# Gated windowed cross-attention with mask, followed by top-8 routed expert biases

A Trainium2 kernel in Tile, and a series of changes to it. Each change is traced through the code, then its result is given.

The kernel walks 32 chunks of 512 columns (8 batches, `NCH` = 4) as half-chunk groups `g`. Each group of the loop runs scores, maxima, exponentials and division for its own windows, while it transposes group `g - 1`, weighs the values of group `g - 2`, prepares half of the queries and keys of chunk `nxt` and, where `g` is odd, normalizes chunk `nxt + 1`. TensorE writes eight PSUM banks (four `sc`, two `tr`, two `mm`); ScalarE does exponentials and most copies out, VectorE reductions and biases, and GpSimdE the block sums and divisions. Tiles of one tag share the `bufs` slots of their pool or tag, and the order of the code under `tc.manual_schedule()`, with waits generated from the tile accesses, orders writers and readers. Later stages add the attention to `xr` in place, choose experts once per batch, and store the scaled result.

## The inputs

The reference program's inputs, by name, type and shape:

~~~text
x: float32 [8, 512, 2048]
ctx_4096: float32 [8, 512, 2048]
mask_Bx1x4096_ff1: float32 [8, 1, 2048]
g_xattn: float32 [1]
g_ffn: float32 [1]
L0_xattn_Wq: float32 [256, 512]
L0_xattn_bq: float32 [256]
L0_xattn_Wk: float32 [256, 512]
L0_xattn_bk: float32 [256]
L0_xattn_Wv: float32 [256, 512]
L0_xattn_bv: float32 [256]
L0_xattn_Wo: float32 [512, 256]
L0_xattn_bo: float32 [512]
L0_ffn_router_weight: float32 [64, 2048]
L0_ffn_router_bias: float32 [64]
L0_ffn_expert_bias: float32 [64, 2048]
~~~

## The kernel

This version passes the check below.

~~~python
import math
from contextlib import ExitStack
import concourse.bass as bass
import concourse.tile as tile
from concourse import mybir
from concourse.masks import make_identity
from concourse._compat import with_exitstack
F32 = mybir.dt.float32
BF16 = mybir.dt.bfloat16
AF = mybir.ActivationFunctionType
ALU = mybir.AluOpType
AX = mybir.AxisListType
PSUM = bass.MemoryType.PSUM
P = 128
EPS = 1e-5
NEG = -1e9
def bf16_terms(value, n):
    import ml_dtypes
    terms = []
    for _ in range(n):
        t = float(ml_dtypes.bfloat16(value))
        terms.append(t)
        value -= t
    assert value == 0.0
    return terms
@with_exitstack
def flamingo_gated_kernel(
    ctx: ExitStack,
    tc: tile.TileContext,
    x: bass.AP,
    c: bass.AP,
    masks: bass.AP,
    g_xattn: bass.AP,
    g_ffn: bass.AP,
    wqT: bass.AP,
    bq: bass.AP,
    wkT: bass.AP,
    bk: bass.AP,
    wvT: bass.AP,
    bv: bass.AP,
    woT: bass.AP,
    bo: bass.AP,
    rwT: bass.AP,
    rb: bass.AP,
    eb: bass.AP,
    out: bass.AP,
):
    nc = tc.nc
    B, D, S = x.shape
    DK = wqT.shape[1]
    E = eb.shape[0]
    H = 8
    DH = DK // H
    W = P
    NM = D // P
    NE = DK // P
    HR = P // DH
    CW = 512
    NCH = S // CW
    NPP = 2
    HW = NPP * W
    NH = CW // HW
    NK = S // P
    KC = CW // P
    NC = B * NCH
    NG = NC * NH
    SPB = NCH * NH
    SW = 512
    scale = 1.0 / math.sqrt(DH)
    const = ctx.enter_context(tc.tile_pool(name="const", bufs=1))
    work = ctx.enter_context(tc.tile_pool(name="work", bufs=2))
    small = ctx.enter_context(tc.tile_pool(name="small", bufs=2))
    ps_sc = ctx.enter_context(tc.tile_pool(name="ps_sc", bufs=1, space=PSUM))
    ps_tr = ctx.enter_context(tc.tile_pool(name="ps_tr", bufs=2, space=PSUM))
    ps_mm = ctx.enter_context(tc.tile_pool(name="ps_mm", bufs=2, space=PSUM))
    ctx.enter_context(tc.manual_schedule())
    def columns(ch):
        return slice((ch % NCH) * CW, (ch % NCH + 1) * CW)
    def rows_of(t, b, cs):
        return t[b, :, cs].rearrange("(m p) s -> p m s", p=P)
    raw, xn, cxs, mks, xr = {}, {}, {}, {}, {}
    def load_raw(b, i):
        m, j = i // (S // SW), i % (S // SW)
        t = work.tile([P, SW], F32, tag="raw", name=f"raw_{b}_{i}")
        nc.sync.dma_start(t, x[b, m * P : (m + 1) * P, j * SW : (j + 1) * SW])
        raw[b, i] = t
    def load_xn(ch):
        t = work.tile([P, NM, CW], F32, tag="xn", name=f"xn_{ch}")
        nc.sync.dma_start(t, rows_of(x, ch // NCH, columns(ch)))
        xn[ch] = t
    def load_cx(ch, h, queue=nc.sync):
        t = work.tile([P, NM, HW], F32, tag="cx", name=f"cx_{ch}_{h}")
        s0 = (ch % NCH) * CW + h * HW
        queue.dma_start(t, rows_of(c, ch // NCH, slice(s0, s0 + HW)))
        cxs[ch, h] = t
    def load_mask(ch):
        t = work.tile([P, CW], F32, tag="mk", name=f"mk_{ch}", bufs=4)
        nc.sync.dma_start(t, masks[ch // NCH, :, columns(ch)].to_broadcast([P, CW]))
        mks[ch] = t
    def load_xr(ch, queue=nc.sync):
        t = work.tile([P, NM, CW], F32, tag="xr", name=f"xr_{ch}", bufs=6)
        queue.dma_start(t, rows_of(x, ch // NCH, columns(ch)))
        xr[ch] = t
    wv_sb = const.tile([P, NM, DK], F32, name="wv_sb")
    wq_sb = const.tile([P, NM, DK], F32, name="wq_sb")
    wk_sb = const.tile([P, NM, DK], F32, name="wk_sb")
    wo_sb = const.tile([P, NE, D], F32, name="wo_sb")
    rw_sb = const.tile([P, NK, E], F32, name="rw_sb")
    eb_sb = const.tile([2 * E, S], F32, name="eb_sb")
    bv_sb = const.tile([P, DK], F32, name="bv_sb")
    rb_sb = const.tile([P, E], F32, name="rb_sb")
    bq_sb = const.tile([P, NE], F32, name="bq_sb")
    bk_sb = const.tile([P, NE], F32, name="bk_sb")
    bo_sb = const.tile([P, NM], F32, name="bo_sb")
    gates = const.tile([P, 2], F32, name="gates")
    nc.scalar.dma_start(bv_sb, bv.partition_broadcast(P))
    nc.sync.dma_start(wv_sb, wvT.rearrange("(m p) e -> p m e", p=P))
    load_cx(0, 0, nc.scalar)
    load_xr(0)
    load_xr(1, nc.scalar)
    load_cx(0, 1)
    load_xr(2)
    load_xr(3, nc.scalar)
    nc.sync.dma_start(wq_sb, wqT.rearrange("(m p) e -> p m e", p=P))
    nc.scalar.dma_start(wk_sb, wkT.rearrange("(m p) e -> p m e", p=P))
    load_mask(0)
    with nc.allow_non_contiguous_dma(reason="short bias vectors onto partitions"):
        nc.scalar.dma_start(bq_sb, bq.rearrange("(t p) -> p t", p=P))
        nc.scalar.dma_start(bk_sb, bk.rearrange("(t p) -> p t", p=P))
        nc.scalar.dma_start(bo_sb, bo.rearrange("(t p) -> p t", p=P))
    nc.scalar.dma_start(gates[:, 0:1], g_xattn.partition_broadcast(P))
    nc.scalar.dma_start(gates[:, 1:2], g_ffn.partition_broadcast(P))
    nc.scalar.dma_start(rb_sb, rb.partition_broadcast(P))
    def load_later_weights():
        nc.sync.dma_start(wo_sb, woT.rearrange("(t p) d -> p t d", p=P))
        nc.sync.dma_start(rw_sb, rwT.rearrange("(k p) e -> p k e", p=P))
        for i in range(2):
            nc.sync.dma_start(eb_sb[i * E : (i + 1) * E, :], eb)
    ident = const.tile([P, P], F32, name="ident")
    make_identity(nc, ident)
    ident2 = const.tile([P, E], F32, name="ident2")
    for i in range(2):
        nc.vector.tensor_copy(
            ident2[i * E : (i + 1) * E, :], ident[i * E : (i + 1) * E, i * E : (i + 1) * E]
        )
    ones = const.tile([P, P], F32, name="ones")
    nc.vector.memset(ones, 1.0)
    negw = const.tile([P, P], BF16, name="negw")
    nc.vector.memset(negw, 0.0)
    terms = bf16_terms(NEG, 3)
    for r in range(HR):
        for i in reversed(range(3)):
            nc.vector.memset(negw[r * DH : r * DH + i + 1, :], terms[i])
    d1, d2 = slice(0, NM // 2), slice(NM // 2, NM)
    ws = [const.tile([P, NM // 2, DK], F32, name=f"ws{i}") for i in (1, 2, 4)]
    ws1, ws2, ws4 = ws
    w11, w12, w21, w22 = wk_sb[:, d1, :], wk_sb[:, d2, :], wq_sb[:, d1, :], wq_sb[:, d2, :]
    def weight_sums():
        nc.gpsimd.tensor_tensor(ws1, w21, w22, ALU.add)
        nc.gpsimd.tensor_tensor(ws2, ws1, w11, ALU.subtract)
        nc.gpsimd.tensor_tensor(ws4, w12, ws2, ALU.subtract)
    def weight_sums_in_place():
        nc.vector.tensor_tensor(w21, w11, w21, ALU.subtract)
        nc.vector.tensor_scalar(w22, w22, -1.0, None, ALU.mult)
    half = const.tile([P, NM], F32, name="half")
    nc.vector.memset(half, -0.5)
    tgates = const.tile([P, 2], F32, name="tgates")
    rwsum = const.tile([P, E], F32, name="rwsum")
    def prepare():
        nc.scalar.activation(tgates, gates, AF.Tanh)
        nc.vector.tensor_scalar_mul(bo_sb, bo_sb, tgates[:, 0:1])
        nc.gpsimd.tensor_scalar_mul(wo_sb, wo_sb, tgates[:, 0:1])
        nc.gpsimd.tensor_scalar_mul(eb_sb, eb_sb, tgates[:, 1:2])
        pr = ps_tr.tile([P, E], F32, tag="tr", name="pr")
        for k in range(NK):
            nc.tensor.matmul(pr, ones, rw_sb[:, k, :], start=(k == 0), stop=(k == NK - 1))
        nc.scalar.copy(rwsum, pr)
    st1, ln1, st2, lns, nmrs = {}, {}, {}, {}, {}
    def aggregate(st, n, name):
        mv = small.tile([P, NM, 2], F32, tag="mv", name=f"mv{name}", bufs=4)
        for m in range(NM):
            nc.vector.bn_aggr(mv[:, m, :], st[:, m, :n, :])
        v = small.tile([P, NM], F32, tag="var", name=f"v{name}")
        nc.vector.tensor_scalar(v, mv[:, :, 1], EPS, None, ALU.add)
        r = small.tile([P, NM], F32, tag="rstd", name=f"rs{name}", bufs=4)
        nc.gpsimd.tensor_tensor(r, v, half, ALU.pow)
        lns[name] = mv, v, r
    def refine(name):
        mv, v, r = lns.pop(name)
        y = small.tile([P, NM], F32, tag="newton", name=f"y{name}")
        nc.vector.tensor_tensor(y, r, r, ALU.mult)
        nc.vector.tensor_tensor(y, y, v, ALU.mult)
        nc.vector.tensor_scalar(y, y, -0.5, 1.5, ALU.mult, ALU.add)
        nc.vector.tensor_tensor(r, r, y, ALU.mult)
        nmean = small.tile([P, NM], F32, tag="nmean", name=f"nmean{name}", bufs=4)
        nc.vector.tensor_scalar(nmean, mv[:, :, 0], -1.0, None, ALU.mult)
        return nmean, r
    def statistics(b, m, piece, x_):
        if b not in st1:
            st1[b] = small.tile([P, NM, S // 512, 6], F32, tag="st1", name=f"st1_{b}")
        nc.vector.bn_stats(st1[b][:, m, piece, :], x_)
    def stats_x(b, i):
        per = S // SW
        m, j = i // per, i % per
        t = raw.pop((b, i))
        for k in range(SW // 512):
            statistics(b, m, j * (SW // 512) + k, t[:, k * 512 : (k + 1) * 512])
    def norm(ch, engines=None):
        nmean, rs = ln1[ch // NCH]
        if ch // NCH not in nmrs:
            nmr = small.tile([P, NM], F32, tag="nmr", name=f"nmr_{ch}")
            nc.vector.tensor_tensor(nmr, nmean, rs, ALU.mult)
            nmrs[ch // NCH] = nmr
        source = xn.get(ch)
        if source is None:
            source = xr[ch]
            xn[ch] = work.tile([P, NM, CW], F32, tag="xn", name=f"xn_{ch}")
        for m in range(NM):
            e = engines[m] if engines else nc.scalar
            if e is nc.scalar:
                e.activation(
                    xn[ch][:, m, :], source[:, m, :], AF.Identity,
                    bias=nmrs[ch // NCH][:, m : m + 1], scale=rs[:, m : m + 1],
                )
                continue
            e.tensor_scalar(
                xn[ch][:, m, :], source[:, m, :], nmean[:, m : m + 1], rs[:, m : m + 1],
                ALU.add, ALU.mult,
            )
    xts = {}
    c1, c2 = slice(0, CW // 2), slice(CW // 2, CW)
    def sums_of_x(ch, k):
        b11, b12 = xn[ch][:, d1, c1], xn[ch][:, d1, c2]
        b21, b22 = xn[ch][:, d2, c1], xn[ch][:, d2, c2]
        if k == 0:
            xts[ch] = work.tile([P, 3, NM // 2, CW // 2], F32, tag="xt", name=f"xt_{ch}", bufs=1)
        t2, t3, t4 = (xts[ch][:, i, :, :] for i in range(3))
        if k == 0:
            nc.gpsimd.tensor_tensor(t3, b22, b12, ALU.subtract)
        elif k == 1:
            nc.gpsimd.tensor_tensor(t2, t3, b11, ALU.add)
        else:
            nc.gpsimd.tensor_tensor(b12, b12, b11, ALU.subtract)
            nc.gpsimd.tensor_tensor(t4, t2, b21, ALU.subtract)
    qss, kss, vTs, m01s, mnegs = {}, {}, {}, {}, {}
    def mask(ch):
        m01 = work.tile([P, CW], F32, tag="m01", name=f"m01_{ch}", bufs=1)
        nc.vector.tensor_scalar(m01, mks[ch], 0.0, scale, ALU.is_gt, ALU.mult)
        mneg = work.tile([P, CW], BF16, tag="mneg", name=f"mneg_{ch}")
        nc.vector.tensor_scalar(mneg, m01, 0.0, None, ALU.is_equal)
        m01s[ch], mnegs[ch] = m01, mneg
        qss[ch] = work.tile([P, NE, CW], F32, tag="qs", name=f"qs_{ch}")
        kss[ch] = work.tile([P, NE, CW], F32, tag="ks", name=f"ks_{ch}")
    late = []
    def product(shape, name, r=None):
        if late:
            late.append(late.pop(0))
            r = late[0]
        if r is not None:
            return ps_sc.tile(shape, F32, tag=f"sc{r}", name=name)
        return ps_mm.tile(shape, F32, tag="mm", name=name)
    def projected(w_sb, ch, e, name):
        pt = product([P, CW], f"{name}_{ch}_{e}")
        for m in range(NM):
            nc.tensor.matmul(
                pt, w_sb[:, m, e * P : (e + 1) * P], xn[ch][:, m, :],
                start=(m == 0), stop=(m == NM - 1),
            )
        return pt
    def queries(ch, e):
        pq = projected(wq_sb, ch, e, "pq")
        nc.vector.tensor_scalar(qss[ch][:, e, :], pq, bq_sb[:, e : e + 1], None, ALU.add)
    def keys(ch, e):
        pk = projected(wk_sb, ch, e, "pk")
        nc.vector.scalar_tensor_tensor(
            kss[ch][:, e, :], pk, bk_sb[:, e : e + 1], m01s[ch], ALU.add, ALU.mult
        )
    def queries_and_keys(ch, e, between):
        es = slice(e * P, (e + 1) * P)
        x_, t_ = xn[ch], xts[ch]
        q, k = qss[ch][:, e, :], kss[ch][:, e, :]
        bq_, bk_, m01 = bq_sb[:, e : e + 1], bk_sb[:, e : e + 1], m01s[ch]
        s1, s5, u2, u4 = (
            work.tile([P, CW // 2], F32, tag=t, name=f"{t}_{ch}_{e}", bufs=1)
            for t in ("s1", "s5", "u2", "u4")
        )
        banks = [product([P, 2, CW // 2], f"qk_{ch}_{e}_0")]
        def block(i, w_, xb):
            out_ = banks[i // 2][:, i % 2, :]
            for j in range(NM // 2):
                nc.tensor.matmul(
                    out_, w_[:, j, es], xb[:, j, :], start=(j == 0), stop=(j == NM // 2 - 1)
                )
            return out_
        p1 = block(0, w11, x_[:, d1, c1])
        p6 = block(1, ws2, t_[:, 0, :, :])
        nc.vector.tensor_copy(s1, p1)
        nc.vector.tensor_tensor(u2, p6, s1, ALU.add)
        banks.append(product([P, 2, CW // 2], f"qk_{ch}_{e}_1"))
        p2 = block(2, w12, x_[:, d2, c1])
        p5 = block(3, ws1, x_[:, d1, c2])
        nc.vector.scalar_tensor_tensor(k[:, c1], p2, bk_, s1, ALU.add, ALU.add)
        nc.vector.tensor_copy(s5, p5)
        nc.gpsimd.tensor_tensor(u4, u2, s5, ALU.add)
        between(0)
        banks.append(product([P, 2, CW // 2], f"qk_{ch}_{e}_2"))
        p7 = block(4, w21, t_[:, 1, :, :])
        p3 = block(5, ws4, x_[:, d2, c2])
        u3 = work.tile([P, CW // 2], F32, tag="s1", name=f"u3_{ch}_{e}", bufs=1)
        nc.vector.scalar_tensor_tensor(u3, p7, bq_, u2, ALU.add, ALU.add)
        nc.gpsimd.tensor_tensor(q[:, c2], u3, s5, ALU.add)
        nc.vector.scalar_tensor_tensor(k[:, c2], p3, bk_, u4, ALU.add, ALU.add)
        between(1)
        banks.append(product([P, 2, CW // 2], f"qk_{ch}_{e}_3"))
        p4 = block(6, w22, t_[:, 2, :, :])
        nc.vector.tensor_tensor(q[:, c1], p4, u3, ALU.add)
        nc.vector.tensor_tensor(k, k, m01, ALU.mult)
    pvs = {}
    def values(ch, h, i, r=None):
        if i == 0:
            pvs[ch, h] = product([P, NPP, DK], f"pv_{ch}_{h}", r)
        cx, pv = cxs[ch, h], pvs[ch, h]
        for m in range(NM):
            nc.tensor.matmul(
                pv[:, i, :], cx[:, m, i * W : (i + 1) * W], wv_sb[:, m, :],
                start=(m == 0), stop=(m == NM - 1),
            )
    def values_out(ch, h):
        pv = pvs.pop((ch, h))
        del cxs[ch, h]
        vT = work.tile([P, NPP, DK], F32, tag="vT", name=f"vT_{ch}_{h}", bufs=4)
        nc.vector.tensor_tensor(vT, pv, bv_sb[:, None, :].to_broadcast([P, NPP, DK]), ALU.add)
        vTs[ch, h] = vT
    pairs = {}
    def scores(g):
        ch, h = g // NH, g % NH
        sc = [ps_sc.tile([P, NPP, NE, W], F32, tag=f"sc{r}", name=f"sc_{g}_{r}") for r in range(HR)]
        rows = [slice(r * DH, (r + 1) * DH) for r in range(HR)]
        bias = mnegs[ch][:, h * HW : (h + 1) * HW].rearrange("p (a w) -> p a w", w=W)
        for r in range(HR):
            nc.tensor.matmul(
                sc[r], negw[rows[r], :],
                bias[rows[r], :, None, :].to_broadcast([DH, NPP, NE, W]),
                start=True, stop=False,
            )
        for i in range(NPP):
            ws = slice(h * HW + i * W, h * HW + (i + 1) * W)
            for e in range(NE):
                for r in range(HR):
                    nc.tensor.matmul(
                        sc[r][:, i, e, :], qss[ch][rows[r], e, ws], kss[ch][rows[r], e, ws],
                        start=False, stop=(i == NPP - 1 and e == NE - 1),
                    )
        nmx = small.tile([P, HR, NPP, NE], F32, tag="nmx", name=f"nmx_{g}")
        at = [work.tile([P, H, W], F32, tag="at", name=f"at_{g}_{i}", bufs=4) for i in range(NPP)]
        rsum = small.tile([P, NPP, H], F32, tag="rsum", name=f"rsum_{g}")
        pairs[g] = {"sc": sc, "nmx": nmx, "at": at, "rsum": rsum, "atT": {}}
    def maxima(g, rs):
        p = pairs[g]
        for r in rs:
            nc.vector.tensor_reduce(p["nmx"][:, r, :, :], p["sc"][r], AX.X, ALU.max, negate=True)
    def exps(g, q):
        p = pairs[g]
        i = q // 2
        for r in (2 * (q % 2), 2 * (q % 2) + 1):
            for e in range(NE):
                h = e * HR + r
                nc.scalar.activation(
                    p["at"][i][:, h, :], p["sc"][r][:, i, e, :], AF.Exp,
                    bias=p["nmx"][:, r, i, e : e + 1], accum_out=p["rsum"][:, i, h : h + 1],
                )
    def divide(g, i, engine=None):
        p = pairs[g]
        rs = p["rsum"][:, i, :]
        nc.vector.reciprocal(rs, rs)
        (engine or nc.gpsimd).tensor_tensor(
            p["at"][i], p["at"][i], rs[:, :, None].to_broadcast([P, H, W]), ALU.mult
        )
    os_ = {}
    def turn(g, k):
        p = pairs[g]
        i, e = k // NE, k % NE
        if e == 0:
            p["atT"][i] = work.tile([P, H, W], F32, tag="atT", name=f"atT_{g}_{i}")
        pt = ps_tr.tile([P, HR, W], F32, tag="tr", name=f"pt_{g}_{k}")
        for r in range(HR):
            nc.tensor.transpose(pt[:, r, :], p["at"][i][:, e * HR + r, :], ident)
        p["pt"] = pt
    def turned(g, k):
        p = pairs[g]
        i, e = k // NE, k % NE
        nc.scalar.copy(p["atT"][i][:, e * HR : (e + 1) * HR, :], p.pop("pt"))
    def weigh(g):
        p = pairs[g]
        ch, hf = g // NH, g % NH
        if late:
            pa = product([P, NE, NPP, W], f"pa_{g}")
        else:
            pa = ps_tr.tile([P, NE, NPP, W], F32, tag="tr", name=f"pa_{g}")
        for i in range(NPP):
            for h in range(H):
                e, r = h // HR, h % HR
                nc.tensor.matmul(
                    pa[r * DH : (r + 1) * DH, e, i, :], vTs[ch, hf][:, i, h * DH : (h + 1) * DH],
                    p["atT"][i][:, h, :], start=True, stop=True,
                )
        p["pa"] = pa
    def weighed(g):
        ch, hf = g // NH, g % NH
        if hf == 0:
            os_[ch] = work.tile([P, NE, CW], F32, tag="o", name=f"o_{ch}")
        nc.scalar.copy(
            os_[ch][:, :, hf * HW : (hf + 1) * HW],
            pairs[g]["pa"].rearrange("p e i w -> p e (i w)"),
        )
        del pairs[g], vTs[ch, hf]
    x1T, lgT, pos, pls = {}, {}, {}, {}
    whole = slice(0, CW)
    halves = [slice(i * HW, (i + 1) * HW) for i in range(NH)]
    def gelu(ch, cs=whole):
        o = os_[ch][:, :, cs]
        nc.scalar.activation(o, o, AF.Gelu)
    def attend(ch, m, cs=whole, r=None):
        po = product([P, CW], f"po_{ch}_{m}_{cs.start}", r)
        for e in range(NE):
            nc.tensor.matmul(
                po[:, cs], wo_sb[:, e, m * P : (m + 1) * P], os_[ch][:, e, cs],
                start=(e == 0), stop=(e == NE - 1),
            )
        xc = xr[ch][:, m, cs]
        t = work.tile([P, CW], F32, tag="x1T", name=f"t_{ch}_{m}_{cs.start}", bufs=4)
        nc.vector.scalar_tensor_tensor(
            t[:, cs], po[:, cs], bo_sb[:, m : m + 1], mks[ch][:, cs], ALU.add, ALU.mult
        )
        nc.gpsimd.tensor_tensor(xc, t[:, cs], xc, ALU.add)
    st2n = {}
    def statistics2(ch, m, cs=whole):
        b = ch // NCH
        if b not in st2:
            st2[b] = small.tile([P, NM, NCH + 1, 6], F32, tag="st2", name=f"st2_{b}")
        n = st2n.get((b, m), 0)
        st2n[b, m] = n + 1
        nc.vector.bn_stats(st2[b][:, m, n, :], xr[ch][:, m, cs])
    def turn_x(ch, k):
        px = ps_tr.tile([P, NM, P], F32, tag="tr", name=f"px_{ch}_{k}")
        for m in range(NM):
            nc.tensor.transpose(px[:, m, :], xr[ch][:, m, k * P : (k + 1) * P], ident)
        t = work.tile([P, NM, P], F32, tag="x1T", name=f"x1T_{ch}_{k}", bufs=4)
        nc.scalar.copy(t, px)
        x1T[ch, k] = t
    def logits(ch):
        pl = product([P, D], f"pl_{ch}")
        for k in range(KC):
            rows = slice((k % 2) * E, (k % 2 + 1) * E)
            nc.tensor.matmul(
                pl[rows, :], rw_sb[:, (ch % NCH) * KC + k, :],
                x1T.pop((ch, k)).rearrange("p m d -> p (m d)"),
                start=(k < 2), stop=(k >= KC - 2),
            )
        pls[ch] = pl
    def logits_out(ch):
        b = ch // NCH
        pl = pls.pop(ch)
        if ch % NCH == 0:
            lgT[b] = work.tile([P, D], F32, tag="lgT", name=f"lgT_{b}", bufs=1)
            nc.vector.tensor_copy(lgT[b], pl)
        else:
            nc.vector.tensor_tensor(lgT[b], pl, lgT[b], ALU.add)
    experts = {}
    def gather(b):
        pg = ps_tr.tile([P, NM, E], F32, tag="tr", name=f"pg_{b}")
        t = lgT.pop(b)
        for m in range(NM):
            nc.tensor.matmul(
                pg[:, m, :], t[:, m * P : (m + 1) * P], ident2, start=True, stop=True
            )
        lg = small.tile([P, NM, E], F32, tag="lg", name=f"lg_{b}", bufs=1)
        nc.scalar.copy(lg, pg)
        experts[b]["lg"] = lg
    def choose(b):
        t = experts[b]
        lg, rs, nmean = t["lg"], t["rs"], t["nmean"]
        for m in range(NM):
            nc.vector.scalar_tensor_tensor(
                lg[:, m, :], rwsum, nmean[:, m : m + 1], lg[:, m, :], ALU.mult, ALU.add
            )
        for m in range(NM):
            nc.vector.scalar_tensor_tensor(
                lg[:, m, :], lg[:, m, :], rs[:, m : m + 1], rb_sb, ALU.mult, ALU.add
            )
        nm = small.tile([P, NM], F32, tag="nm", name=f"nm_{b}")
        nc.vector.tensor_reduce(nm, lg, AX.X, ALU.max, negate=True)
        es = small.tile([P, NM], F32, tag="es", name=f"es_{b}")
        t.update(es=es, nm=nm)
    def choose_exps(b):
        t = experts[b]
        lg, es, nm = t["lg"], t["es"], t["nm"]
        for m in range(NM):
            nc.scalar.activation(
                lg[:, m, :], lg[:, m, :], AF.Exp, bias=nm[:, m : m + 1],
                accum_out=es[:, m : m + 1],
            )
    def select(b):
        t = experts[b]
        lg, es = t["lg"], t["es"]
        nc.vector.reciprocal(es, es)
        nc.vector.tensor_tensor(lg, lg, es[:, :, None].to_broadcast([P, NM, E]), ALU.mult)
        top = small.tile([P, NM, 8], F32, tag="top", name=f"top_{b}")
        rest = small.tile([P, NM, E], F32, tag="rest", name=f"rest_{b}", bufs=1)
        for m in range(NM):
            nc.vector.max(top[:, m, :], lg[:, m, :])
        for m in range(NM):
            nc.vector.match_replace(rest[:, m, :], top[:, m, :], lg[:, m, :], 0.0)
        nc.vector.tensor_tensor(rest, lg, rest, ALU.subtract)
        a = small.tile([P, NM], F32, tag="xa", name=f"xa_{b}")
        d = small.tile([P, NM], F32, tag="xd", name=f"xd_{b}")
        nc.vector.tensor_reduce(a, top, AX.X, ALU.add)
        nc.vector.tensor_tensor(a, a, t["rs"], ALU.mult)
        nc.vector.tensor_scalar_mul(a, a, tgates[:, 1:2])
        nc.vector.tensor_tensor(d, a, t["nmean"], ALU.mult)
        nc.vector.tensor_scalar(a, a, 1.0, None, ALU.add)
        t.update(a=a, d=d, rest=rest)
    def turn_weights(b):
        t = experts[b]
        rest = t.pop("rest")
        wT = small.tile([P, NM // 2, P], F32, tag="wT", name=f"wT_{b}", bufs=1)
        pw = product([P, NM // 2, P], f"pw_{b}", None if late else 1)
        for mp in range(NM // 2):
            nc.tensor.transpose(
                pw[:, mp, :], rest[:, 2 * mp : 2 * mp + 2, :].rearrange("p m e -> p (m e)"), ident
            )
        nc.scalar.copy(wT, pw)
        t["wT"] = wT
    def scale_x(b, k, on_act=False):
        t = experts[b]
        j, mp = k // 2, k % 2
        for m in (2 * mp, 2 * mp + 1):
            xc = xr[b * NCH + j][:, m, :]
            a, d = t["a"][:, m : m + 1], t["d"][:, m : m + 1]
            if on_act:
                nc.scalar.activation(xc, xc, AF.Identity, bias=d, scale=a)
            else:
                nc.gpsimd.tensor_scalar(xc, xc, a, d, ALU.mult, ALU.add)
    def mix(b, k):
        t = experts[b]
        j, mp = k // 2, k % 2
        ch, js = b * NCH + j, slice(j * CW, (j + 1) * CW)
        pb = []
        for i in range(2):
            rows = slice(i * E, (i + 1) * E)
            pt = product([P, CW], f"pb_{b}_{k}_{i}")
            nc.tensor.matmul(pt, t["wT"][rows, mp, :], eb_sb[rows, js], start=True, stop=True)
            pb.append(pt)
        for i in range(2):
            xc = xr[ch][:, 2 * mp + i, :]
            nc.vector.tensor_tensor(xc, pb[i], xc, ALU.add)
        nc.sync.dma_start(
            rows_of(out, b, columns(ch))[:, 2 * mp : 2 * mp + 2, :],
            xr[ch][:, 2 * mp : 2 * mp + 2, :],
        )
        if mp == 1:
            del xr[ch]
    def whole_values(ch, h):
        for i in range(NPP):
            values(ch, h, i)
        values_out(ch, h)
    def piece_of_first(j):
        for m in range(NM):
            statistics(0, m, j, xr[j][:, m, :])
    for i in range(NPP):
        values(0, 0, i)
    load_cx(1, 0)
    piece_of_first(0)
    values_out(0, 0)
    piece_of_first(1)
    for i in range(NPP):
        values(0, 1, i)
    load_cx(1, 1)
    load_later_weights()
    piece_of_first(2)
    values_out(0, 1)
    piece_of_first(3)
    aggregate(st1.pop(0), S // 512, "1_0")
    mask(0)
    ln1[0] = refine("1_0")
    norm(0, [nc.vector, nc.gpsimd] * 2)
    for i in range(NPP):
        values(1, 0, i)
    values_out(1, 0)
    weight_sums()
    for e in range(NE):
        queries(0, e)
    weight_sums_in_place()
    norm(1, [nc.gpsimd] * 4)
    sums_of_x(1, 0)
    for e in range(NE):
        keys(0, e)
    sums_of_x(1, 1)
    sums_of_x(1, 2)
    whole_values(1, 1)
    nc.scalar.activation(tgates, gates, AF.Tanh)
    nc.vector.tensor_scalar_mul(bo_sb, bo_sb, tgates[:, 0:1])
    load_mask(1)
    NPIECE = NM * S // SW
    queue = [(b, i) for b in range(1, B) for i in range(NPIECE)]
    for i in range(2):
        load_raw(*queue.pop(0))
    def router_sums():
        pr = ps_tr.tile([P, E], F32, tag="tr", name="pr")
        for k in range(NK):
            nc.tensor.matmul(pr, ones, rw_sb[:, k, :], start=(k == 0), stop=(k == NK - 1))
        nc.scalar.copy(rwsum, pr)
    LAG = 12
    PER = NPIECE // SPB
    last = NC - 1
    pieces_left = [(b, i) for b in range(1, B) for i in range(NPIECE)]
    for g in range(NG - NH):
        ch, h = g // NH, g % NH
        even = h == 0
        nxt = ch + 1
        g1 = g - 1 if g >= 1 else None
        g2 = g - 2 if g >= 2 else None
        n_pieces = [2, 4, 4, 3, 3][g] if g < 5 else PER
        pieces = [pieces_left.pop(0) for _ in range(n_pieces) if pieces_left]
        mb, mk = (g - LAG) // SPB, (g - LAG) % SPB
        steps = [mk] if mb >= 0 else []
        xch = ch - 2 if even and ch >= 2 else None
        lch = ch - 2 if not even and ch >= 2 else None
        pch = ch - 1 if not even and ch >= 1 else None
        vals = [] if nxt in (1, last) else [(nxt, h)]
        b4 = ch // NCH - 1
        fin = g % SPB if b4 >= 0 else None
        def turn_(k):
            if g1 is not None:
                turn(g1, k)
                turned(g1, k)
        def turn_x_(k):
            if xch is not None:
                turn_x(xch, k)
        if even:
            if nxt > 1:
                load_cx(nxt, 1)
            if nxt < last and nxt + 1 >= NCH:
                load_xn(nxt + 1)
        elif nxt < last:
            load_cx(nxt + 1, 0)
        if even and NCH <= ch - 1:
            load_xr(ch - 1)
        scores(g)
        if g2 is not None:
            weigh(g2)
            weighed(g2)
        maxima(g, (0, 1))
        maxima(g, (2, 3))
        exps(g, 0)
        if even:
            if xch is not None:
                for m in (2, 3):
                    attend(xch, m)
                del os_[xch], mks[xch]
            exps(g, 1)
            mask(nxt)
            turn_(0)
            turn_(1)
            exps(g, 2)
            exps(g, 3)
            if fin != 4:
                for k in steps:
                    scale_x(mb, k)
            divide(g, 0)
            if g == 0:
                load_mask(2)
        else:
            if lch is not None:
                logits(lch)
                logits_out(lch)
            turn_(0)
            if fin == 5 and b4 + 2 < B:
                aggregate(st1.pop(b4 + 2), S // 512, f"1_{b4 + 2}")
            if g == 5:
                aggregate(st1.pop(1), S // 512, "1_1")
            for k in steps:
                scale_x(mb, k)
            if pch is not None:
                gelu(pch)
        def between(i):
            if even:
                turn_x_(i)
            elif i == 0:
                turn_(1)
                exps(g, 1)
                if fin == 3:
                    gather(b4)
            else:
                exps(g, 2)
                turn_(2)
                if pch is not None and nxt < last:
                    load_mask(nxt + 1)
        queries_and_keys(nxt, h, between)
        if not even:
            exps(g, 3)
            divide(g, 0)
        if fin == 5 and b4 + 2 < B:
            ln1[b4 + 2] = refine(f"1_{b4 + 2}")
        if g == 5:
            ln1[1] = refine("1_1")
        if fin == 3:
            choose(b4)
        if not even and nxt < last:
            norm(nxt + 1)
            sums_of_x(nxt + 1, 0)
        divide(g, 1)
        if fin == 4:
            select(b4)
        if even and xch is not None:
            for m in range(NM):
                statistics2(xch, m)
        def stats():
            for b, i in pieces:
                stats_x(b, i)
                if queue:
                    load_raw(*queue.pop(0))
        if fin != 4:
            stats()
        if fin == 2:
            aggregate(st2.pop(b4), NCH, f"2_{b4}")
        if even:
            turn_x_(2)
            for c_, h_ in vals:
                values(c_, h_, 0, 0)
                turn_(2)
                values(c_, h_, 1)
            if not vals:
                turn_(2)
            for c_, h_ in vals:
                values_out(c_, h_)
            if fin == 4:
                stats()
            turn_x_(3)
            if fin == 4:
                turn_weights(b4)
            turn_(3)
            if fin == 4:
                for k in steps:
                    scale_x(mb, k)
            if fin == 2:
                nmean, rs = refine(f"2_{b4}")
                experts[b4] = {"nmean": nmean, "rs": rs}
        else:
            turn_(3)
            if fin == 3:
                choose_exps(b4)
            for c_, h_ in vals:
                values(c_, h_, 0, 0)
                values(c_, h_, 1)
                values_out(c_, h_)
            if pch is not None:
                for m in (0, 1):
                    attend(pch, m, r=m + 1)
            if nxt < last:
                sums_of_x(nxt + 1, 1)
                sums_of_x(nxt + 1, 2)
        if g == 1:
            router_sums()
            nc.gpsimd.tensor_scalar_mul(wo_sb, wo_sb, tgates[:, 0:1])
        if g == 3:
            nc.gpsimd.tensor_scalar_mul(eb_sb, eb_sb, tgates[:, 1:2])
        for k in steps:
            mix(mb, k)
    z, b, h0 = last, B - 1, NG - NH
    load_xr(z - 1)
    scores(h0)
    weigh(h0 - 2)
    weighed(h0 - 2)
    maxima(h0, (0, 1))
    maxima(h0, (2, 3))
    exps(h0, 0)
    for m in (2, 3):
        attend(z - 2, m)
    for k in (2, 3):
        scale_x(b - 1, k)
    exps(h0, 1)
    divide(h0, 0)
    turn(h0 - 1, 0)
    turned(h0 - 1, 0)
    values(z, 0, 0)
    turn(h0 - 1, 1)
    turned(h0 - 1, 1)
    values(z, 0, 1)
    values_out(z, 0)
    exps(h0, 2)
    exps(h0, 3)
    divide(h0, 1)
    turn_x(z - 2, 0)
    values(z, 1, 0)
    turn_x(z - 2, 1)
    values(z, 1, 1)
    values_out(z, 1)
    for m in range(NM):
        statistics2(z - 2, m)
    turn(h0 - 1, 2)
    turned(h0 - 1, 2)
    turn_x(z - 2, 2)
    mix(b - 1, 2)
    turn(h0 - 1, 3)
    turned(h0 - 1, 3)
    turn_x(z - 2, 3)
    mix(b - 1, 3)
    load_xr(z)
    g = h0 + 1
    scores(g)
    weigh(g - 2)
    weighed(g - 2)
    maxima(g, (0, 1))
    maxima(g, (2, 3))
    logits(z - 2)
    logits_out(z - 2)
    exps(g, 0)
    for k in (0, 1):
        turn(g - 1, k)
        turned(g - 1, k)
    exps(g, 1)
    divide(g, 0)
    for k in (2, 3):
        turn(g - 1, k)
        turned(g - 1, k)
    exps(g, 2)
    for k in (4, 5, 6, 7):
        scale_x(b - 1, k)
    mix(b - 1, 4)
    weigh(g - 1)
    weighed(g - 1)
    exps(g, 3)
    divide(g, 1)
    for k in (0, 1):
        turn(g, k)
        turned(g, k)
    gelu(z - 1)
    mix(b - 1, 5)
    for k in (2, 3):
        turn(g, k)
        turned(g, k)
    late += [0, 1, 2, 3, None, None]
    weigh(g)
    weighed(g)
    gelu(z)
    mix(b - 1, 6)
    for m in range(NM):
        attend(z - 1, m)
    mix(b - 1, 7)
    for k in range(KC):
        attend(z, k)
        turn_x(z - 1, k)
    spare = small.tile([P, 1], F32, name="spare")
    nc.scalar.activation(spare, half[:, 0:1], AF.Exp)
    logits(z - 1)
    logits_out(z - 1)
    for m in range(NM):
        statistics2(z - 1, m)
        statistics2(z, m)
    for k in range(KC):
        turn_x(z, k)
    aggregate(st2.pop(b), NCH, f"2_{b}")
    logits(z)
    logits_out(z)
    nmean, rs = refine(f"2_{b}")
    experts[b] = {"nmean": nmean, "rs": rs}
    gather(b)
    choose(b)
    choose_exps(b)
    select(b)
    turn_weights(b)
    for k in range(2 * NCH):
        scale_x(b, k, k % 2 == 0)
    for k in range(2 * NCH):
        mix(b, k)
_TRANSPOSED = ["L0_xattn_Wq", "L0_xattn_Wk", "L0_xattn_Wv", "L0_xattn_Wo", "L0_ffn_router_weight"]
_INS = [
    "x", "ctx_4096", "mask_Bx1x4096_ff1", "g_xattn", "g_ffn",
    "L0_xattn_Wq", "L0_xattn_bq", "L0_xattn_Wk", "L0_xattn_bk", "L0_xattn_Wv", "L0_xattn_bv",
    "L0_xattn_Wo", "L0_xattn_bo",
    "L0_ffn_router_weight", "L0_ffn_router_bias", "L0_ffn_expert_bias",
]
_OUT = ((8, 512, 2048), "float32")
def kernel(**inputs):
    import numpy as np
    import concourse.bacc as bacc
    from concourse.bass_utils import run_bass_kernel_spmd
    nc = bacc.Bacc("TRN2", target_bir_lowering=False, num_devices=1)
    arrays, args = {}, []
    for name in _INS:
        a = np.asarray(inputs[name])
        a = np.ascontiguousarray(a.T if name in _TRANSPOSED else a)
        arrays[f"in_{name}"] = a
        args.append(
            nc.dram_tensor(f"in_{name}", a.shape, mybir.dt.from_np(a.dtype), kind="ExternalInput").ap()
        )
    shape, dtype = _OUT
    res = nc.dram_tensor(
        "out_dram", shape, mybir.dt.from_np(np.dtype(dtype)), kind="ExternalOutput"
    ).ap()
    with tile.TileContext(nc) as tc:
        flamingo_gated_kernel(tc, *args, res)
    r = run_bass_kernel_spmd(nc, [arrays], core_ids=[0])
    return r.results[0]["out_dram"]
~~~

## The check

Each version is built for the chip and then run in the instruction-level simulator with its race detector on. The run must end, and the outputs must be finite and agree with the reference within bounds. A version can fail by a data race (a PSUM bank conflict among them), a semaphore race, a deadlock, NaN or inf, wrong values, a read of memory that it has not written, or a refusal by the build. The simulator fills memory that was never written with NaN and refuses most reads of bytes that still belong to an earlier tile. Tile gives a tile its slot at its first write; tiles of one tag take their slots in the order in which the code first writes them, while other ready work may be reordered; a deadlock over slots is found when the kernel is built.

## Change 1, to the kernel above

~~~diff
--- before.py
+++ after.py
@@ -205,7 +205,7 @@
         t = raw.pop((b, i))
         for k in range(SW // 512):
             statistics(b, m, j * (SW // 512) + k, t[:, k * 512 : (k + 1) * 512])
-    def norm(ch, engines=None):
+    def norm(ch, ms=range(NM), engines=None):
         nmean, rs = ln1[ch // NCH]
         if ch // NCH not in nmrs:
             nmr = small.tile([P, NM], F32, tag="nmr", name=f"nmr_{ch}")
@@ -215,7 +215,7 @@
         if source is None:
             source = xr[ch]
             xn[ch] = work.tile([P, NM, CW], F32, tag="xn", name=f"xn_{ch}")
-        for m in range(NM):
+        for m in ms:
             e = engines[m] if engines else nc.scalar
             if e is nc.scalar:
                 e.activation(
@@ -583,7 +583,7 @@
     aggregate(st1.pop(0), S // 512, "1_0")
     mask(0)
     ln1[0] = refine("1_0")
-    norm(0, [nc.vector, nc.gpsimd] * 2)
+    norm(0, engines=[nc.vector, nc.gpsimd] * 2)
     for i in range(NPP):
         values(1, 0, i)
     values_out(1, 0)
@@ -591,7 +591,7 @@
     for e in range(NE):
         queries(0, e)
     weight_sums_in_place()
-    norm(1, [nc.gpsimd] * 4)
+    norm(1, engines=[nc.gpsimd] * 4)
     sums_of_x(1, 0)
     for e in range(NE):
         keys(0, e)
@@ -706,10 +706,11 @@
             ln1[1] = refine("1_1")
         if fin == 3:
             choose(b4)
+        divide(g, 1)
         if not even and nxt < last:
-            norm(nxt + 1)
+            if (nxt + 1) % NCH == 0:
+                norm(nxt + 1)
             sums_of_x(nxt + 1, 0)
-        divide(g, 1)
         if fin == 4:
             select(b4)
         if even and xch is not None:
@@ -732,6 +733,8 @@
                 values(c_, h_, 1)
             if not vals:
                 turn_(2)
+            if nxt < last and (nxt + 1) % NCH:
+                norm(nxt + 1, (0, 1))
             for c_, h_ in vals:
                 values_out(c_, h_)
             if fin == 4:
@@ -740,6 +743,8 @@
             if fin == 4:
                 turn_weights(b4)
             turn_(3)
+            if nxt < last and (nxt + 1) % NCH:
+                norm(nxt + 1, (2, 3))
             if fin == 4:
                 for k in steps:
                     scale_x(mb, k)
~~~

The change gives `norm` a parameter `ms`, splits it for most chunks into calls on blocks (0, 1) and (2, 3) in the even group, and moves `divide(g, 1)` ahead of the odd group's `norm`. Two things are to be checked: whether `xn[nxt + 1]` finds its slot's last readers already issued, and whether the second call's `source` holds written, unnormalized data for every chunk.

`work` has `bufs=2`, so tag `xn` has two slots. The head first writes `xn_0`, then `xn_1`, so the tile of chunk 2 takes the slot of `xn_0`. The readers of `xn_0` are the matmuls of `queries(0, e)` and `keys(0, e)`, all written before the loop. Chunk 3 takes the slot of `xn_1` in group 2, after `queries_and_keys(nxt, h, between)` read it last in group 1. Both slots come free.

In group 0, `nxt + 1` is 2, and `load_xn` is skipped because 2 is below `NCH` = 4. The call `norm(nxt + 1, (0, 1))` gets None from `xn.get(ch)`, takes `xr[2]` as source and stores a new tile in `xn[2]`. ScalarE writes its blocks 0 and 1.

The call `norm(nxt + 1, (2, 3))` runs `source = xn.get(ch)` again and now receives that new tile. Its activation for `m` = 2 reads `source[:, m, :]`. The writes to the tile so far cover blocks 0 and 1, so block 2 is unwritten and its bytes still belong to `xn_0`.

Verdict: it reads memory that it has not written, or goes out of bounds.

Result: the version read memory that it had not written, or went out of bounds.

~~~text
RuntimeError: Attempt to read data for sbuf tensor xn_2_387 (id: 75) accessed memory that's potentially conflicting with
  - xn_0_213 (line 217, id: 50)
~~~

## Change 2, to the kernel above

~~~diff
--- before.py
+++ after.py
@@ -205,17 +205,16 @@
         t = raw.pop((b, i))
         for k in range(SW // 512):
             statistics(b, m, j * (SW // 512) + k, t[:, k * 512 : (k + 1) * 512])
-    def norm(ch, engines=None):
+    def norm(ch, ms=range(NM), engines=None):
         nmean, rs = ln1[ch // NCH]
         if ch // NCH not in nmrs:
             nmr = small.tile([P, NM], F32, tag="nmr", name=f"nmr_{ch}")
             nc.vector.tensor_tensor(nmr, nmean, rs, ALU.mult)
             nmrs[ch // NCH] = nmr
-        source = xn.get(ch)
-        if source is None:
-            source = xr[ch]
+        source = xr[ch] if ch < NCH else xn[ch]
+        if ch not in xn:
             xn[ch] = work.tile([P, NM, CW], F32, tag="xn", name=f"xn_{ch}")
-        for m in range(NM):
+        for m in ms:
             e = engines[m] if engines else nc.scalar
             if e is nc.scalar:
                 e.activation(
@@ -583,7 +582,7 @@
     aggregate(st1.pop(0), S // 512, "1_0")
     mask(0)
     ln1[0] = refine("1_0")
-    norm(0, [nc.vector, nc.gpsimd] * 2)
+    norm(0, engines=[nc.vector, nc.gpsimd] * 2)
     for i in range(NPP):
         values(1, 0, i)
     values_out(1, 0)
@@ -591,7 +590,7 @@
     for e in range(NE):
         queries(0, e)
     weight_sums_in_place()
-    norm(1, [nc.gpsimd] * 4)
+    norm(1, engines=[nc.gpsimd] * 4)
     sums_of_x(1, 0)
     for e in range(NE):
         keys(0, e)
@@ -681,35 +680,32 @@
                 aggregate(st1.pop(1), S // 512, "1_1")
             for k in steps:
                 scale_x(mb, k)
-            if pch is not None:
-                gelu(pch)
+            divide(g, 0)
         def between(i):
             if even:
                 turn_x_(i)
             elif i == 0:
                 turn_(1)
-                exps(g, 1)
                 if fin == 3:
                     gather(b4)
+                if pch is not None:
+                    gelu(pch)
             else:
-                exps(g, 2)
                 turn_(2)
                 if pch is not None and nxt < last:
                     load_mask(nxt + 1)
         queries_and_keys(nxt, h, between)
-        if not even:
-            exps(g, 3)
-            divide(g, 0)
         if fin == 5 and b4 + 2 < B:
             ln1[b4 + 2] = refine(f"1_{b4 + 2}")
         if g == 5:
             ln1[1] = refine("1_1")
         if fin == 3:
             choose(b4)
+        divide(g, 1)
         if not even and nxt < last:
-            norm(nxt + 1)
+            if (nxt + 1) % NCH == 0:
+                norm(nxt + 1)
             sums_of_x(nxt + 1, 0)
-        divide(g, 1)
         if fin == 4:
             select(b4)
         if even and xch is not None:
@@ -732,6 +728,8 @@
                 values(c_, h_, 1)
             if not vals:
                 turn_(2)
+            if nxt < last and (nxt + 1) % NCH:
+                norm(nxt + 1, (0, 1))
             for c_, h_ in vals:
                 values_out(c_, h_)
             if fin == 4:
@@ -740,6 +738,8 @@
             if fin == 4:
                 turn_weights(b4)
             turn_(3)
+            if nxt < last and (nxt + 1) % NCH:
+                norm(nxt + 1, (2, 3))
             if fin == 4:
                 for k in steps:
                     scale_x(mb, k)
~~~

The change splits `norm` over blocks, takes its source from `xr[ch]` for `ch < NCH`, and in odd groups changes the calls of `exps`, `divide` and `gelu` around `queries_and_keys`. Two things are to be checked: whether both `norm` calls read written, unnormalized blocks, and whether every head of `at` and `rsum` that `divide` reads in an odd group has been written by `exps`.

In group 0 both calls of `norm` for chunk 2 take `xr[2]`, which `load_xr(2)` filled in the head. `attend` adds into `xr[2]` only from group 7 on. Chunk 3 reads `xr[3]` the same way in group 2. From chunk 4 on, `load_xn` writes all four blocks first, and the blocks (0, 1) and (2, 3) do not overlap. The sources are written and unnormalized.

`exps(g, q)` covers window `i = q // 2` and two values of `r`, with `h = e * HR + r` and `HR` = 4. So `exps(g, 0)` writes heads 0, 1, 4 and 5 of window 0, and heads 2, 3, 6 and 7 need `exps(g, 1)`. The diff removes `exps(g, 1)`, `exps(g, 2)` and `exps(g, 3)` from odd groups.

In group 1, `divide(g, 0)` follows `exps(g, 0)` and `turn_(0)`. Its `nc.vector.reciprocal(rs, rs)` reads all eight sums of `p["rsum"][:, 0, :]`. Four of them no `exps` has written, and `rsum_1` is the second tile of a two-slot tag and sits in a fresh slot, so their bytes were never written. `divide(g, 1)`, whose eight sums are all missing, comes later in the group.

Verdict: it reads memory that it has not written, or goes out of bounds.

Result: the version read memory that it had not written, or went out of bounds.

~~~text
RuntimeError: Attempt to read data for sbuf tensor rsum_1_421 (id: 80) accessed memory that's partially uninitialized
~~~

## Change 3, to the kernel above

~~~diff
--- before.py
+++ after.py
@@ -205,17 +205,16 @@
         t = raw.pop((b, i))
         for k in range(SW // 512):
             statistics(b, m, j * (SW // 512) + k, t[:, k * 512 : (k + 1) * 512])
-    def norm(ch, engines=None):
+    def norm(ch, ms=range(NM), engines=None):
         nmean, rs = ln1[ch // NCH]
         if ch // NCH not in nmrs:
             nmr = small.tile([P, NM], F32, tag="nmr", name=f"nmr_{ch}")
             nc.vector.tensor_tensor(nmr, nmean, rs, ALU.mult)
             nmrs[ch // NCH] = nmr
-        source = xn.get(ch)
-        if source is None:
-            source = xr[ch]
+        source = xr[ch] if ch < NCH else xn[ch]
+        if ch not in xn:
             xn[ch] = work.tile([P, NM, CW], F32, tag="xn", name=f"xn_{ch}")
-        for m in range(NM):
+        for m in ms:
             e = engines[m] if engines else nc.scalar
             if e is nc.scalar:
                 e.activation(
@@ -583,7 +582,7 @@
     aggregate(st1.pop(0), S // 512, "1_0")
     mask(0)
     ln1[0] = refine("1_0")
-    norm(0, [nc.vector, nc.gpsimd] * 2)
+    norm(0, engines=[nc.vector, nc.gpsimd] * 2)
     for i in range(NPP):
         values(1, 0, i)
     values_out(1, 0)
@@ -591,7 +590,7 @@
     for e in range(NE):
         queries(0, e)
     weight_sums_in_place()
-    norm(1, [nc.gpsimd] * 4)
+    norm(1, engines=[nc.gpsimd] * 4)
     sums_of_x(1, 0)
     for e in range(NE):
         keys(0, e)
@@ -706,10 +705,11 @@
             ln1[1] = refine("1_1")
         if fin == 3:
             choose(b4)
+        divide(g, 1)
         if not even and nxt < last:
-            norm(nxt + 1)
+            if (nxt + 1) % NCH == 0:
+                norm(nxt + 1)
             sums_of_x(nxt + 1, 0)
-        divide(g, 1)
         if fin == 4:
             select(b4)
         if even and xch is not None:
@@ -732,6 +732,8 @@
                 values(c_, h_, 1)
             if not vals:
                 turn_(2)
+            if nxt < last and (nxt + 1) % NCH:
+                norm(nxt + 1, (0, 1))
             for c_, h_ in vals:
                 values_out(c_, h_)
             if fin == 4:
@@ -740,6 +742,8 @@
             if fin == 4:
                 turn_weights(b4)
             turn_(3)
+            if nxt < last and (nxt + 1) % NCH:
+                norm(nxt + 1, (2, 3))
             if fin == 4:
                 for k in steps:
                     scale_x(mb, k)
~~~

The change splits `norm` for most chunks into two calls in the even group, with `xr[ch]` as source for `ch < NCH` and `xn[ch]` otherwise, and moves `divide(g, 1)` earlier. Two things are to be checked: whether the second call reads blocks that are written and not yet normalized, and whether `xn[nxt + 1]` takes a slot whose last readers are already issued.

Chunks 2 and 3 are normalized in groups 0 and 2, with `xr[2]` and `xr[3]` as source in both calls; `load_xr(2)` and `load_xr(3, nc.scalar)` filled these in the head. `attend` first adds into `xr[2]` in group 7 and into `xr[3]` in group 9. From chunk 4 on, `load_xn(nxt + 1)` at the top of the even group writes four blocks, and the calls with (0, 1) and (2, 3) each rewrite their own two in place. Multiples of 4 skip both calls and get one `norm` in the odd group, after `refine`. Every block is read written, and is normalized once before `sums_of_x`.

A chunk c from 2 on is first written in group 2c - 4. Its slot held chunk c - 2, whose last matmuls are in `queries_and_keys` of group 2c - 5; for c = 2 they are `keys(0, e)` in the head. The slot's readers are issued.

The earlier `divide(g, 1)` reads window 1, which `exps(g, 2)` and `exps(g, 3)` fill before it in both kinds of group.

Verdict: it passes the check.

Result: the version passed the check.

## Change 4, on top of change 3

~~~diff
--- before.py
+++ after.py
@@ -166,34 +166,35 @@
     nc.vector.memset(half, -0.5)
     tgates = const.tile([P, 2], F32, name="tgates")
     rwsum = const.tile([P, E], F32, name="rwsum")
-    def prepare():
-        nc.scalar.activation(tgates, gates, AF.Tanh)
-        nc.vector.tensor_scalar_mul(bo_sb, bo_sb, tgates[:, 0:1])
-        nc.gpsimd.tensor_scalar_mul(wo_sb, wo_sb, tgates[:, 0:1])
-        nc.gpsimd.tensor_scalar_mul(eb_sb, eb_sb, tgates[:, 1:2])
-        pr = ps_tr.tile([P, E], F32, tag="tr", name="pr")
-        for k in range(NK):
-            nc.tensor.matmul(pr, ones, rw_sb[:, k, :], start=(k == 0), stop=(k == NK - 1))
-        nc.scalar.copy(rwsum, pr)
+    spare = const.tile([P, 1], F32, name="spare")
+    def table_of_exps():
+        nc.scalar.activation(spare, half[:, 0:1], AF.Exp)
     st1, ln1, st2, lns, nmrs = {}, {}, {}, {}, {}
-    def aggregate(st, n, name):
-        mv = small.tile([P, NM, 2], F32, tag="mv", name=f"mv{name}", bufs=4)
-        for m in range(NM):
+    def aggregate(st, n, name, m0=0, m1=NM):
+        if name not in lns:
+            lns[name] = (
+                small.tile([P, NM, 2], F32, tag="mv", name=f"mv{name}", bufs=4),
+                small.tile([P, NM], F32, tag="var", name=f"v{name}"),
+                small.tile([P, NM], F32, tag="rstd", name=f"rs{name}", bufs=4),
+                small.tile([P, NM], F32, tag="newton", name=f"y{name}"),
+                small.tile([P, NM], F32, tag="nmean", name=f"nmean{name}", bufs=4),
+            )
+        mv, v, r = lns[name][:3]
+        ms = slice(m0, m1)
+        for m in range(m0, m1):
             nc.vector.bn_aggr(mv[:, m, :], st[:, m, :n, :])
-        v = small.tile([P, NM], F32, tag="var", name=f"v{name}")
-        nc.vector.tensor_scalar(v, mv[:, :, 1], EPS, None, ALU.add)
-        r = small.tile([P, NM], F32, tag="rstd", name=f"rs{name}", bufs=4)
-        nc.gpsimd.tensor_tensor(r, v, half, ALU.pow)
-        lns[name] = mv, v, r
-    def refine(name):
-        mv, v, r = lns.pop(name)
-        y = small.tile([P, NM], F32, tag="newton", name=f"y{name}")
-        nc.vector.tensor_tensor(y, r, r, ALU.mult)
-        nc.vector.tensor_tensor(y, y, v, ALU.mult)
-        nc.vector.tensor_scalar(y, y, -0.5, 1.5, ALU.mult, ALU.add)
-        nc.vector.tensor_tensor(r, r, y, ALU.mult)
-        nmean = small.tile([P, NM], F32, tag="nmean", name=f"nmean{name}", bufs=4)
-        nc.vector.tensor_scalar(nmean, mv[:, :, 0], -1.0, None, ALU.mult)
+        nc.vector.tensor_scalar(v[:, ms], mv[:, ms, 1], EPS, None, ALU.add)
+        nc.gpsimd.tensor_tensor(r[:, ms], v[:, ms], half[:, ms], ALU.pow)
+    def refine(name, m0=0, m1=NM):
+        mv, v, r, y, nmean = lns[name]
+        ms = slice(m0, m1)
+        nc.vector.tensor_tensor(y[:, ms], r[:, ms], r[:, ms], ALU.mult)
+        nc.vector.tensor_tensor(y[:, ms], y[:, ms], v[:, ms], ALU.mult)
+        nc.vector.tensor_scalar(y[:, ms], y[:, ms], -0.5, 1.5, ALU.mult, ALU.add)
+        nc.vector.tensor_tensor(r[:, ms], r[:, ms], y[:, ms], ALU.mult)
+        nc.vector.tensor_scalar(nmean[:, ms], mv[:, ms, 0], -1.0, None, ALU.mult)
+        if m1 == NM:
+            del lns[name]
         return nmean, r
     def statistics(b, m, piece, x_):
         if b not in st1:
@@ -207,7 +208,7 @@
             statistics(b, m, j * (SW // 512) + k, t[:, k * 512 : (k + 1) * 512])
     def norm(ch, ms=range(NM), engines=None):
         nmean, rs = ln1[ch // NCH]
-        if ch // NCH not in nmrs:
+        if ch // NCH not in nmrs and not engines:
             nmr = small.tile([P, NM], F32, tag="nmr", name=f"nmr_{ch}")
             nc.vector.tensor_tensor(nmr, nmean, rs, ALU.mult)
             nmrs[ch // NCH] = nmr
@@ -215,7 +216,7 @@
         if ch not in xn:
             xn[ch] = work.tile([P, NM, CW], F32, tag="xn", name=f"xn_{ch}")
         for m in ms:
-            e = engines[m] if engines else nc.scalar
+            e = engines[m % 2] if engines else nc.scalar
             if e is nc.scalar:
                 e.activation(
                     xn[ch][:, m, :], source[:, m, :], AF.Identity,
~~~

The change lets `aggregate` and `refine` work on block ranges over tiles kept in `lns`, replaces `prepare` with `table_of_exps`, skips `nmr` when `engines` is given, and indexes `engines[m % 2]`. Two things are to be checked: whether `nmrs` has its entry before any ScalarE `norm` reads it, and whether each `lns` tile is fully written before `refine` reads it and keeps its slot until its last reader.

`norm(0, engines=[nc.vector, nc.gpsimd] * 2)` and `norm(1, engines=[nc.gpsimd] * 4)` now skip `nmr`. With `engines[m % 2]` they pick VectorE or GpSimdE for every `m`, and that path takes its scalars from `nmean` and `rs`, not from `nmrs`. The first ScalarE call for batch 0 is `norm(nxt + 1, (0, 1))` in group 0. There `engines` is None and `nmrs` lacks key 0, so `nmr` is written before the activations take it as bias. Later batches write theirs in the `norm` of their first chunk.

Every call of `aggregate` and `refine` uses `m0=0, m1=NM`, so `ms` covers all four columns. `aggregate` writes `mv`, `v` and `r`; `refine` first writes `y` from `r` and `nmean` from `mv`, then deletes the entry. Each `aggregate` is followed by its `refine` in the same group, or within the head or the tail, before the next `aggregate`, so one entry is open at a time.

`rstd` and `nmean` have four slots, and their tiles come in the order "1_0", "1_1", "2_0", "1_2", "2_1" and so on, so a slot returns after at least 16 groups. `ln1` values are read for at most 5 groups after `refine`, and `experts` values for at most 2.

Verdict: it passes the check.

Result: the version passed the check.
